# Quantise-and-transpose pipeline of the first stage: even chunks transposed in fp32 and rounded on the way out of PSUM, odd chunks rounded first as before

A Trainium2 kernel in raw Bass, reviewed for correctness before it was run.

## The reference

~~~python
import numpy as np
import jax
import jax.numpy as jnp
def _softmax(x, axis=-1):
    return jax.nn.softmax(x, axis=axis)
def _gelu(x):
    return jax.nn.gelu(x, approximate=True)
def _silu(x):
    return jax.nn.silu(x)
def _sigmoid(x):
    return jax.nn.sigmoid(x)
def _layernorm(x, axis=-1, eps=1e-5):
    m = jnp.mean(x, axis=axis, keepdims=True)
    v = jnp.var(x, axis=axis, keepdims=True)
    return (x - m) / jnp.sqrt(v + eps)
def _scatter_add(tgt, idx, src, axis=0):
    return tgt.at[idx].add(src)
def _segment_sum(src, seg, n):
    return jax.ops.segment_sum(src, seg, n)
kernel_name = 'mk_conv_preact_d2_conv_nchw256_f6e5a5'
def setup_inputs(seed: int = 0):
    np.random.seed(seed)
    _w = jnp.asarray
    def _rec_inputs():
        import jax
        import jax.numpy as jnp
        _gk = jax.random.key(seed)
        x = -0.0006537 + 1.001 * jax.random.normal(jax.random.fold_in(_gk, 1), (1, 256, 96, 96), jnp.float32)
        return x
    x = _rec_inputs()
    def _L0_conv_setup():
        import jax, jax.numpy as jnp
        import numpy as np
        CUTOFF = 0.05
        def _freq_filter(x_chw, filter_type):
            x = jax.lax.stop_gradient(x_chw)
            C, H, W = x.shape
            a = jnp.abs(x)
            mn = a.min(axis=(1, 2), keepdims=True)
            ptp = a.max(axis=(1, 2), keepdims=True) - mn
            q = jnp.floor(255.0 * (a - mn) / ptp)
            f = jnp.fft.fftshift(jnp.fft.fft2(q), axes=(-2, -1))
            crow, ccol = (H // 2, W // 2)
            dr, dc = (int(CUTOFF * crow), int(CUTOFF * ccol))
            m = jnp.zeros((H, W), dtype=q.dtype)
            m = m.at[crow - dr:crow + dr, ccol - dc:ccol + dc].set(1.0)
            if filter_type == 'low_pass':
                m = 1.0 - m
            out = jnp.abs(jnp.fft.ifft2(jnp.fft.ifftshift(f * m, axes=(-2, -1))))
            return out.astype(x_chw.dtype)
        def _conv1x1(x, w, b):
            return jnp.einsum('oc,bchw->bohw', w, x) + b[None, :, None, None]
        key = jax.random.key(seed)
        ks = jax.random.split(key, 7)
        B, C, H, W = (1, 256, 96, 96)
        fuse = jax.random.normal(ks[0], (B, C, H, W), dtype=jnp.float32)
        s = 1.0 / np.sqrt(C)
        Wq = jax.random.normal(ks[1], (C, C), dtype=jnp.float32) * s
        bq = jax.random.normal(ks[2], (C,), dtype=jnp.float32) * 0.01
        Wk = jax.random.normal(ks[3], (C, C), dtype=jnp.float32) * s
        bk = jax.random.normal(ks[4], (C,), dtype=jnp.float32) * 0.01
        Wv = jax.random.normal(ks[5], (C, C), dtype=jnp.float32) * s
        bv = jax.random.normal(ks[6], (C,), dtype=jnp.float32) * 0.01
        return {'fuse': fuse, 'Wq': Wq, 'bq': bq, 'Wk': Wk, 'bk': bk, 'Wv': Wv, 'bv': bv}
    _L0_conv_all = _L0_conv_setup()
    _L0_conv_in = {k: v for k, v in _L0_conv_all.items() if k in ('Wq', 'bq', 'Wk', 'bk', 'Wv', 'bv', )}
    del _L0_conv_all
    def _L1_conv_setup():
        import jax, jax.numpy as jnp
        import numpy as np
        K = 4
        def grid_sample_bilinear_zeros(img, grid):
            b, c, H, W = img.shape
            h, w = (grid.shape[1], grid.shape[2])
            ix = (grid[..., 0] + 1.0) * (W * 0.5) - 0.5
            iy = (grid[..., 1] + 1.0) * (H * 0.5) - 0.5
            x0 = jnp.floor(ix)
            y0 = jnp.floor(iy)
            wx1 = ix - x0
            wx0 = 1.0 - wx1
            wy1 = iy - y0
            wy0 = 1.0 - wy1
            x0i = x0.astype(jnp.int32)
            y0i = y0.astype(jnp.int32)
            x1i = x0i + 1
            y1i = y0i + 1
            imgf = img.reshape(b, c, H * W)
            N = h * w
            def gather(xi, yi, wgt):
                valid = (xi >= 0) & (xi < W) & (yi >= 0) & (yi < H)
                xc = jnp.clip(xi, 0, W - 1)
                yc = jnp.clip(yi, 0, H - 1)
                idx = (yc * W + xc).reshape(b, 1, N)
                g = jnp.take_along_axis(imgf, jnp.broadcast_to(idx, (b, c, N)), axis=2)
                wv = (wgt * valid.astype(img.dtype)).reshape(b, 1, N)
                return g * wv
            out = gather(x0i, y0i, wx0 * wy0) + gather(x1i, y0i, wx1 * wy0) + gather(x0i, y1i, wx0 * wy1) + gather(x1i, y1i, wx1 * wy1)
            return out.reshape(b, c, h, w)
        key = jax.random.key(seed)
        ks = jax.random.split(key, 8)
        b, c, h, w = (8, 256, 96, 96)
        out_ch = 256
        x = jax.random.normal(ks[0], (b, c, h, w), dtype=jnp.float32)
        Wc = jax.random.normal(ks[1], (out_ch, c), dtype=jnp.float32) * 0.02
        bc = jax.random.normal(ks[2], (out_ch,), dtype=jnp.float32) * 0.02
        Woff = jax.random.normal(ks[3], (K, 2, c), dtype=jnp.float32) * 0.02
        boff = jax.random.normal(ks[4], (K, 2), dtype=jnp.float32) * 0.02
        Wwt = jax.random.normal(ks[5], (K, c), dtype=jnp.float32) * 0.02
        bwt = jax.random.normal(ks[6], (K,), dtype=jnp.float32) * 0.02
        return {'x': x, 'Wc': Wc, 'bc': bc, 'Woff': Woff, 'boff': boff, 'Wwt': Wwt, 'bwt': bwt}
    _L1_conv_all = _L1_conv_setup()
    _L1_conv_in = {k: v for k, v in _L1_conv_all.items() if k in ('Wc', 'bc', 'Woff', 'boff', 'Wwt', 'bwt', )}
    del _L1_conv_all
    return {
        "x": x,
        "L0_conv_Wq": _L0_conv_in["Wq"],
        "L0_conv_bq": _L0_conv_in["bq"],
        "L0_conv_Wk": _L0_conv_in["Wk"],
        "L0_conv_bk": _L0_conv_in["bk"],
        "L0_conv_Wv": _L0_conv_in["Wv"],
        "L0_conv_bv": _L0_conv_in["bv"],
        "L1_conv_Wc": _L1_conv_in["Wc"],
        "L1_conv_bc": _L1_conv_in["bc"],
        "L1_conv_Woff": _L1_conv_in["Woff"],
        "L1_conv_boff": _L1_conv_in["boff"],
        "L1_conv_Wwt": _L1_conv_in["Wwt"],
        "L1_conv_bwt": _L1_conv_in["bwt"],
    }
def reference(x, L0_conv_Wq, L0_conv_bq, L0_conv_Wk, L0_conv_bk, L0_conv_Wv, L0_conv_bv, L1_conv_Wc, L1_conv_bc, L1_conv_Woff, L1_conv_boff, L1_conv_Wwt, L1_conv_bwt):
    import jax
    import jax.numpy as jnp
    def _L0_conv_ref(fuse, Wq, bq, Wk, bk, Wv, bv):
        import jax, jax.numpy as jnp
        import numpy as np
        CUTOFF = 0.05
        def _freq_filter(x_chw, filter_type):
            x = jax.lax.stop_gradient(x_chw)
            C, H, W = x.shape
            a = jnp.abs(x)
            mn = a.min(axis=(1, 2), keepdims=True)
            ptp = a.max(axis=(1, 2), keepdims=True) - mn
            q = jnp.floor(255.0 * (a - mn) / ptp)
            f = jnp.fft.fftshift(jnp.fft.fft2(q), axes=(-2, -1))
            crow, ccol = (H // 2, W // 2)
            dr, dc = (int(CUTOFF * crow), int(CUTOFF * ccol))
            m = jnp.zeros((H, W), dtype=q.dtype)
            m = m.at[crow - dr:crow + dr, ccol - dc:ccol + dc].set(1.0)
            if filter_type == 'low_pass':
                m = 1.0 - m
            out = jnp.abs(jnp.fft.ifft2(jnp.fft.ifftshift(f * m, axes=(-2, -1))))
            return out.astype(x_chw.dtype)
        def _conv1x1(x, w, b):
            return jnp.einsum('oc,bchw->bohw', w, x) + b[None, :, None, None]
        B, C, H, W = fuse.shape
        scale = 1.0 / C ** 0.5
        FQ = jnp.broadcast_to(_freq_filter(fuse[0], 'high_pass'), fuse.shape)
        FK = jnp.broadcast_to(_freq_filter(fuse[0], 'low_pass'), fuse.shape)
        fuse_Query = _conv1x1(FQ, Wq, bq).reshape(B, C, H * W)
        fuse_Q_mask = fuse_Query.reshape(B * H, C * W)
        fuse_Query_t = jnp.transpose(fuse_Query, (0, 2, 1))
        fuse_Key = _conv1x1(FK, Wk, bk).reshape(B, C, H * W)
        Fuse_Q_mask = jnp.max(fuse_Q_mask, axis=0, keepdims=True)
        mask_KQ = jnp.einsum('bnc,bcm->bnm', fuse_Query_t, fuse_Key) * scale
        mask_KQ = jax.nn.softmax(mask_KQ, axis=0)
        mask_KQ = jnp.max(mask_KQ, axis=1)
        mask_KQ = mask_KQ.reshape(-1, W)
        mask_KQ = jnp.max(mask_KQ, axis=-1, keepdims=True)
        mask = (mask_KQ @ Fuse_Q_mask).reshape(B, C, H, W)
        fuse_Value = _conv1x1(fuse, Wv, bv)
        return fuse_Value + fuse_Value * mask
    def _L1_conv_ref(x, Wc, bc, Woff, boff, Wwt, bwt):
        import jax, jax.numpy as jnp
        import numpy as np
        K = 4
        def grid_sample_bilinear_zeros(img, grid):
            b, c, H, W = img.shape
            h, w = (grid.shape[1], grid.shape[2])
            ix = (grid[..., 0] + 1.0) * (W * 0.5) - 0.5
            iy = (grid[..., 1] + 1.0) * (H * 0.5) - 0.5
            x0 = jnp.floor(ix)
            y0 = jnp.floor(iy)
            wx1 = ix - x0
            wx0 = 1.0 - wx1
            wy1 = iy - y0
            wy0 = 1.0 - wy1
            x0i = x0.astype(jnp.int32)
            y0i = y0.astype(jnp.int32)
            x1i = x0i + 1
            y1i = y0i + 1
            imgf = img.reshape(b, c, H * W)
            N = h * w
            def gather(xi, yi, wgt):
                valid = (xi >= 0) & (xi < W) & (yi >= 0) & (yi < H)
                xc = jnp.clip(xi, 0, W - 1)
                yc = jnp.clip(yi, 0, H - 1)
                idx = (yc * W + xc).reshape(b, 1, N)
                g = jnp.take_along_axis(imgf, jnp.broadcast_to(idx, (b, c, N)), axis=2)
                wv = (wgt * valid.astype(img.dtype)).reshape(b, 1, N)
                return g * wv
            out = gather(x0i, y0i, wx0 * wy0) + gather(x1i, y0i, wx1 * wy0) + gather(x0i, y1i, wx0 * wy1) + gather(x1i, y1i, wx1 * wy1)
            return out.reshape(b, c, h, w)
        b, c, h, w = x.shape
        proj = jnp.einsum('bchw,oc->bohw', x, Wc) + bc[None, :, None, None]
        flows = jnp.einsum('bchw,koc->kbohw', x, Woff) + boff[:, None, :, None, None]
        flows = jnp.transpose(flows, (0, 1, 3, 4, 2))
        logits = jnp.einsum('bchw,kc->bkhw', x, Wwt) + bwt[None, :, None, None]
        weights = jax.nn.softmax(logits, axis=1)
        gy, gx = jnp.meshgrid(jnp.arange(h, dtype=x.dtype), jnp.arange(w, dtype=x.dtype), indexing='ij')
        base = jnp.stack((gx, gy), axis=-1)
        vgrid = base[None, None] + flows
        vx = 2.0 * vgrid[..., 0] / max(w - 1, 1) - 1.0
        vy = 2.0 * vgrid[..., 1] / max(h - 1, 1) - 1.0
        vgrid_scaled = jnp.stack((vx, vy), axis=-1)
        feats = jax.vmap(lambda g: grid_sample_bilinear_zeros(proj, g))(vgrid_scaled)
        out = jnp.einsum('kbohw,bkhw->bohw', feats, weights)
        return out
    def _gn(v, G=32, eps=1e-5):
        B_, C_, H_, W_ = v.shape
        g = v.reshape(B_, G, C_ // G, H_, W_)
        m = jnp.mean(g, axis=(2, 3, 4), keepdims=True)
        s = jnp.var(g, axis=(2, 3, 4), keepdims=True)
        return ((g - m) / jnp.sqrt(s + eps)).reshape(v.shape)
    def _ln_c(v, eps=1e-6):
        m = jnp.mean(v, axis=1, keepdims=True)
        s = jnp.var(v, axis=1, keepdims=True)
        return (v - m) / jnp.sqrt(s + eps)
    def _ln_t(v, eps=1e-5):
        m = jnp.mean(v, axis=-1, keepdims=True)
        s = jnp.var(v, axis=-1, keepdims=True)
        return (v - m) / jnp.sqrt(s + eps)
    def _to_tokens(v):
        B_, C_, H_, W_ = v.shape
        return v.reshape(B_, C_, H_ * W_).transpose(0, 2, 1)
    def _from_tokens(t, like):
        B_, C_, H_, W_ = like.shape
        return t.transpose(0, 2, 1).reshape(B_, C_, H_, W_)
    x = x + _L0_conv_ref(_gn(x), L0_conv_Wq, L0_conv_bq, L0_conv_Wk, L0_conv_bk, L0_conv_Wv, L0_conv_bv)
    x = x + _L1_conv_ref(_gn(x), L1_conv_Wc, L1_conv_bc, L1_conv_Woff, L1_conv_boff, L1_conv_Wwt, L1_conv_bwt)
    return x
_drawn_inputs = setup_inputs
def setup_inputs(seed=0):
    import zlib
    import numpy as np
    out = dict(_drawn_inputs(seed))
    spreads = {}
    factors = {'L0_conv_bq': 200.0,
     'L0_conv_bv': 5.404,
     'L1_conv_Wc': 37.951,
     'L1_conv_bc': 200.0,
     'L1_conv_Woff': 38.835,
     'L1_conv_boff': 64.0,
     'L1_conv_Wwt': 49.393,
     'L1_conv_bwt': 200.0}
    for name, (base, spread) in spreads.items():
        noise = np.random.default_rng([zlib.crc32(name.encode()), seed]).standard_normal(out[name].shape)
        drawn = base * np.exp(spread * noise) if base else spread * noise
        out[name] = jnp.asarray(drawn.astype(out[name].dtype))
    for name, factor in factors.items():
        out[name] = (out[name] * factor).astype(out[name].dtype)
    return out
~~~

## The kernel before

This version passed the check below.

Parts that the change does not touch are left out, as marked.

~~~python
import itertools
from contextlib import ExitStack
import numpy as np
import concourse.bass as bass
from concourse import mybir
F32 = mybir.dt.float32
BF16 = mybir.dt.bfloat16
F32R = mybir.dt.float32r
U32 = mybir.dt.uint32
ALU = mybir.AluOpType
ACT = mybir.ActivationFunctionType
AX_X = mybir.AxisListType.X
ds = bass.ds
P = 128
C, H, W = 256, 96, 96
HW = H * W
CB = C // P
NT = HW // P
GROUPS = 32
PER_GROUP = C // GROUPS
EPS = 1e-5
HEADS = 4
NFLOW = 3 * HEADS
NPROJ = C + NFLOW
LEVELS = 255.0
ROUND = 1.5 * 2.0 ** 23
CHUNK = 512
NCH = HW // CHUNK
QCH = 768
NQ = HW // QCH
QT = QCH // P
CUT = int(0.05 * (H // 2))
SPLITS = 3
ROWS = 32
STACK = SPLITS * ROWS
BLOCKS = 8
THIRD = HW // 3
THIRD_TILES = THIRD // P
def bf16_bits(a):
    u = np.ascontiguousarray(a, np.float32).view(np.uint32).astype(np.uint64)
    return ((u + 0x7FFF + ((u >> 16) & 1)) >> 16).astype(np.uint16)
def from_bits(b):
    return (b.astype(np.uint32) << 16).view(np.float32)
def split3(a):
    out = []
    for _ in range(SPLITS):
        out.append(bf16_bits(a.astype(np.float32)))
        a = a - from_bits(out[-1])
    return out
def high_bits(a):
    u = a.astype(np.float32).view(np.uint32).astype(np.uint64)
    return (((u + 0x7FF + ((u >> 12) & 1)) >> 12) << 12).astype(np.uint32).view(np.float32)
def shape_constants():
    freqs = range(-CUT, CUT)
# ... lines 55 to 58 left out
    def phase(ab):
        return 2 * np.pi * ((ab[0] * yy + ab[1] * xx) % W) / W
    fns = [np.cos(phase(f)) for f in alone] + [np.sin(phase(f)) for f in alone]
    fns += [np.cos(phase(f)) for f in pairs] + [np.sin(phase(f)) for f in pairs] + [np.ones(HW)]
# ... lines 63 to 72 left out
    for s in range(SPLITS):
        for to in range(3):
            for j in range(n):
                sel[s * ROWS + j, 0, to * ROWS + j] = 2.0 if 2 * n_a <= j < 2 * n_a + 2 * n_p else 1.0
            for j in range(n_a):
                sel[s * ROWS + j, 1, to * ROWS + n_a + j] = 1.0
# ... lines 79 to 90 left out
    grid[..., 1:2 * HEADS:2] = (gy * (H / (H - 1.0)) - 0.5)[:, :, None]
    return {
        "ana": ana, "syn": syn, "sel": sel, "group": group,
        "pick": bf16_bits(pick), "grid": grid,
        "ident": np.eye(P, dtype=np.float32), "identb": bf16_bits(np.eye(P)),
    }
def build(nc, x, WqT, bq, WvT, bv, WpT, bp, out):
# ... lines 98 to 101 left out
    table = nc.dram_tensor("table", (HW + W, 2 * C), F32, kind="Internal").ap()
    with ExitStack() as ctx:
        def sb(name, shape, dt=F32):
            return ctx.enter_context(nc.sbuf_tensor(name, shape, dt))
        def sem(name):
            return ctx.enter_context(nc.semaphore(name))
        ps = ctx.enter_context(nc.psum_tensor("ps", [P, 8, CHUNK], F32))
        xs = sb("xs", [P, CB, HW])
        ident = sb("ident", [P, P])
        identb = sb("identb", [P, P], BF16)
        group = sb("group", [P, P])
        small = sb("small", [P, 256])
# ... lines 114 to 121 left out
        def column(name, n=1):
            if name not in col:
                col[name] = (sum(w for _, w in col.values()), n)
            a, w = col[name]
            return small[:, a:a + w]
        for nme in ("mean", "var", "rstd", "nmr", "mg", "mn", "sc", "bvp", "mean1", "var1", "rstd1", "nmr1"):
            column(nme, CB)
# ... lines 129 to 133 left out
        with ExitStack() as c0:
            def sb0(name, shape, dt=F32):
                return c0.enter_context(nc.sbuf_tensor(name, shape, dt))
# ... lines 137 to 139 left out
            mask = pick_mask[:, 3 * C // 2:].bitcast(BF16)
            wq = sb0("wq", [P, CB, C])
            wvs = sb0("wvs", [P, CB, C])
            bqs = sb0("bqs", [P, C], BF16)
            ones = sb0("ones", [P, P], BF16)
            with ExitStack() as c1:
                def sb1(name, shape, dt=F32):
                    return c1.enter_context(nc.sbuf_tensor(name, shape, dt))
                ana = sb1("ana", [P, NT, P], BF16)
                wv = sb1("wv", [P, CB, C])
                stats = sb1("stats", [P, CB, NCH, 6])
                mxs = sb1("mxs", [P, CB, NQ])
                mns = sb1("mns", [P, CB, NQ])
                a_ring = [sb1(f"a_ring{i}", [P, QCH]) for i in range(2)]
                t_ring = [sb1(f"t_ring{i}", [P, QCH]) for i in range(2)]
                u_ring = [sb1(f"u_ring{i}", [P, QCH], BF16) for i in range(2)]
                bq_parts = sb1("bq_parts", [3, 3 * P])
                bq3 = sb1("bq3", [3, C])
                bq_rest, bq_sum, bq_row = (t_ring[1][0:3, i * C:(i + 1) * C] for i in range(3))
                bqp = [bq_parts[:, i * P:(i + 1) * P].bitcast(BF16) for i in range(3)]
                qt_ring = [sb1(f"qt_ring{i}", [P, QT, P], BF16) for i in range(2)]
                PIECES = 6
                x_landed = [[sem(f"x_landed{t}{i}") for i in range(PIECES)] for t in range(CB)]
                w_landed = sem("w_landed")
                ana_landed = sem("ana_landed")
                c_landed = sem("c_landed")
                bq_landed = sem("bq_landed")
                stats_done = sem("stats_done")
                mean_in = sem("mean_in")
                mean_out = sem("mean_out")
                var_in = sem("var_in")
# ... lines 171 to 176 left out
                bvp_ready = sem("bvp_ready")
                abs_ready = sem("abs_ready")
                abs_free = sem("abs_free")
                minmax_done = sem("minmax_done")
                scale_ready = sem("scale_ready")
                a_seen = sem("a_seen")
                bias_step = sem("bias_step")
                u_ready = sem("u_ready")
                transposed = sem("transposed")
                qt_ready = sem("qt_ready")
                qt_free = sem("qt_free")
                v_psum = sem("v_psum")
                v_free = sem("v_free")
                cst_ready = sem("cst_ready")
                def q_psum(slot):
                    return ps[:, 2 * slot, 0:QCH // 2].bitcast(BF16)
                PRE_CHUNKS = NQ
                PRE = CB * PRE_CHUNKS
                FOURS = NQ // 4
                assert NCH - PRE_CHUNKS == CB * FOURS
                with nc.Block(no_gpsimd_drain=True) as block:
                    @block.sync
                    def _(sp):
                        n = HW // PIECES
                        for t in range(CB):
                            for i in range(PIECES):
                                sp.dma_start(xs[:, t, i * n:(i + 1) * n], x_c[t][:, i * n:(i + 1) * n]) \
                                    .then_inc(x_landed[t][i], 16)
                                if t == 0 and i == 0:
                                    sp.dma_start(group[:, :], k_["group"]).then_inc(c_landed, 16)
                                    sp.dma_start(ident[:, :], k_["ident"]).then_inc(c_landed, 16)
                        sp.dma_start(wv[:, :, :], WvT.rearrange("(t p) n -> p t n", p=P)).then_inc(w_landed, 16)
                        sp.dma_start(column("bvp"), bv).then_inc(w_landed, 16)
                        sp.dma_start(ana[:, :, :], k_["ana"].bitcast(BF16)).then_inc(ana_landed, 16)
                        sp.dma_start(identb[:, :], k_["identb"].bitcast(BF16)).then_inc(bq_landed, 16)
                        sp.dma_start(wq[:, :, :], WqT.rearrange("(t p) n -> p t n", p=P)).then_inc(bq_landed, 16)
                        sp.dma_start(wp[:, :, :], WpT.rearrange("(t p) n -> p t n", p=P)).then_inc(bq_landed, 16)
                        sp.dma_start(pick, k_["pick"].bitcast(BF16)).then_inc(bq_landed, 16)
                        for r in range(3):
                            sp.dma_start(bq3[r:r + 1, :], bq.rearrange("(a n) -> a n", a=1)).then_inc(bq_landed, 16)
                        sp.dma_start(column("eye3")[0:3, :], k_["ident"][0:3, 0:3]).then_inc(bq_landed, 16)
                        sp.wait_ge(bq_landed, 16 * 8)
                        sp.wait_ge(ana_landed, 16)
                    @block.vector
                    def _(dve):
                        V = nc.vector
# ... lines 223 to 256 left out
                        for t in range(CB):
                            with dve.Fori(0, NQ // 2) as j:
                                for u in range(2):
                                    dve.wait_ge(abs_ready, j * 2 + (t * NQ + u + 1))
                                    V.tensor_reduce(mxs[:, t, ds(j * 2 + u, 1)], a_ring[u][:, :], AX_X, ALU.max) \
                                        .then_inc(minmax_done, 1)
                                    V.tensor_reduce(mns[:, t, ds(j * 2 + u, 1)], a_ring[u][:, :], AX_X, ALU.min) \
                                        .then_inc(abs_free, 1)
                            dve.wait_ge(minmax_done, NQ * (t + 1))
                            dve.wait_ge(abs_free, NQ * (t + 1))
                            one = slice(t, t + 1)
                            link(dve, V.tensor_reduce(column("mx_")[:, one], mxs[:, t, :], AX_X, ALU.max))
                            link(dve, V.tensor_reduce(column("mn")[:, one], mns[:, t, :], AX_X, ALU.min))
                            link(dve, V.tensor_tensor(column("ptp")[:, one], column("mx_")[:, one], column("mn")[:, one],
                                                      ALU.subtract))
                            link(dve, V.reciprocal(column("rp")[:, one], column("ptp")[:, one]))
                            link(dve, V.tensor_scalar(column("sc")[:, one], column("rp")[:, one],
                                                      LEVELS * (1 + 2.0 ** -22), None, ALU.mult))
                            link(dve, V.scalar_tensor_tensor(column("less_mn")[:, one], column("ptp")[:, one],
                                                             -(0.5 - 2.0 ** -16) / (LEVELS * (1 + 2.0 ** -22)),
                                                             column("mn")[:, one], ALU.mult, ALU.subtract))
                            dve.sem_inc(scale_ready, 1)
                        dve.sem_inc(u_ready, 2)
                        def rounded(n, u):
                            dve.wait_ge(abs_free, n + (CB * NQ + 1))
                            dve.wait_ge(transposed, n + 1)
                            V.tensor_scalar(u_ring[u][:, :], t_ring[u][:, :], ROUND, -ROUND,
                                            ALU.add, ALU.add).then_inc(u_ready, 1)
                        def q_out(n, u):
                            dve.wait_ge(transposed, n + 3)
                            dve.wait_ge(qt_free, n + 1)
                            V.tensor_copy(qt_ring[u][:, :, :].rearrange("p a b -> p (a b)"), q_psum(u)).then_inc(qt_ready, 1)
                        rounded(0, 0)
                        rounded(1, 1)
                        with dve.Fori(1, CB * NQ // 2) as j:
                            for u in range(2):
                                q_out(j * 2 + (u - 2), u)
                                rounded(j * 2 + u, u)
                        for u in range(2):
                            q_out(CB * NQ - 2 + u, u)
                    @block.gpsimd
                    def _(pool):
                        G = nc.gpsimd
                        done = [0]
                        def chain(ins):
                            done[0] += 1
                            ins.then_inc(bias_step, 1)
                            pool.wait_ge(bias_step, done[0])
                        pool.wait_ge(bq_landed, 16 * 8)
                        pool.wait_ge(cst_ready, 4)
                        chain(G.tensor_copy(bqp[0], bq3[:, :]))
                        chain(G.tensor_tensor(bq_rest, bq3[:, :], bqp[0], ALU.subtract))
                        chain(G.tensor_copy(bqp[1], bq_rest))
                        chain(G.tensor_tensor(bq_rest, bq_rest, bqp[1], ALU.subtract))
                        chain(G.tensor_copy(bqp[2], bq_rest))
                        for i in range(3):
                            o = bq_row if i else bq_sum
                            chain(G.tensor_scalar(o, bqp[i], column("eye3")[0:3, i:i + 1], 0.0, ALU.mult, ALU.add))
                            if i:
                                chain(G.tensor_tensor(bq_sum if i == 1 else bqs[0:3, :], bq_sum, bq_row, ALU.add))
                        for t in range(CB):
                            chain(G.tensor_scalar(wp[:, t, C:C + 2 * HEADS], wp[:, t, C:C + 2 * HEADS], W / (W - 1.0), 0.0, ALU.mult, ALU.add))
                        for t in range(CB):
                            pool.wait_ge(scale_ready, t + 1)
                            with pool.Fori(0, NQ // 2) as j:
                                for u in range(2):
                                    n = j * 2 + (t * NQ + u)
                                    pool.wait_ge(abs_ready, n + (CB * NQ + 1))
                                    pool.wait_ge(u_ready, n + 1)
                                    pool.sem_inc(a_seen, 1)
                                    nc.gpsimd.tensor_scalar(t_ring[u][:, :], a_ring[u][:, :], column("less_mn")[:, t:t + 1],
                                                            column("sc")[:, t:t + 1], ALU.add, ALU.mult).then_inc(abs_free, 1)
                    @block.scalar
                    def _(act):
                        S = nc.scalar
                        act.wait_ge(std_in, 1)
                        S.activation(column("std"), column("var"), ACT.Sqrt).then_inc(std_out, 1)
                        def absolute(t, j, u):
                            S.activation(a_ring[u][:, :], xs[:, t, ds(j * (2 * QCH) + u * QCH, QCH)], ACT.Abs,
                                         scale=column("rstd")[:, t:t + 1], bias=column("nmr")[:, t:t + 1]).then_inc(abs_ready, 1)
                        def v_out(n, chunk, ob, slot):
                            act.wait_ge(v_psum, n + 1)
                            S.activation(v[:, ob, ds(chunk * CHUNK, CHUNK)], ps[:, 4 + slot, :], ACT.Identity,
                                         bias=column("bvp")[:, ob:ob + 1]).then_inc(v_free, 1)
                        half = NQ // 2
                        act.wait_ge(norm_ready, 1)
                        absolute(0, 0, 0)
                        absolute(0, 0, 1)
                        act.wait_ge(bvp_ready, 1)
                        for t in range(CB):
                            with act.Fori(0, half - 1) as j:
                                for u in range(2):
                                    n = j * 2 + (t * NQ + u)
                                    act.wait_ge(abs_free, n + 1)
                                    absolute(t, j + 1, u)
                                    v_out(n, j + t * half, u, u)
                            for u in range(2):
                                n = (t + 1) * NQ - 2 + u
                                act.wait_ge(abs_free, n + 1)
                                absolute((t + 1) % CB, 0, u)
                                v_out(n, n // 2, u, u)
                        def two_steps(t, pair):
                            nxt = (t, pair + 1) if pair + 1 < half else (t + 1, 0)
                            for u in range(2):
                                act.wait_ge(abs_free, t * NQ + 2 * pair + u + CB * NQ + 1)
                                absolute(nxt[0], nxt[1], u)
                        for i in range(CB * FOURS):
# ... lines 364 to 371 left out
                    def _(pe):
                        T = nc.tensor
# ... lines 374 to 385 left out
                        m.then_inc(bvp_out, 1)
                        pe.wait_ge(wvs_ready, CB)
                        pe.sem_inc(v_free, 2)
                        pe.sem_inc(transposed, 2)
                        pe.sem_inc(qt_free, 2)
                        def v_unit(n, chunk, ob):
                            pe.wait_ge(v_free, n + 1)
                            for kb in range(CB):
                                m = T.matmul(ps[:, 4 + ob, :], wvs[:, kb, ob * P:(ob + 1) * P],
                                             xs[:, kb, ds(chunk * CHUNK, CHUNK)], start=kb == 0, stop=kb == CB - 1)
                            m.then_inc(v_psum, 1)
                        with pe.Fori(0, PRE // 2) as j:
                            for u in range(2):
                                v_unit(j * 2 + u, j, u)
                        pe.wait_ge(ana_landed, 16)
                        def turn(n, u):
                            pe.wait_ge(u_ready, n + 3)
                            for i in range(QT):
                                m = T.transpose(q_psum(u)[:, i * P:(i + 1) * P], u_ring[u][:, i * P:(i + 1) * P], identb[:, :])
                            m.then_inc(transposed, 1)
                        def v_quarter(n, chunk, i):
                            if i == 0:
                                pe.wait_ge(v_free, n + 2)
                            h, kb = i // 2, i % 2
                            m = T.matmul(ps[:, 4, h * (CHUNK // 2):(h + 1) * (CHUNK // 2)], wvs[:, kb, 0:P],
                                         xs[:, kb, ds(chunk * CHUNK + h * (CHUNK // 2), CHUNK // 2)], start=kb == 0, stop=kb == 1)
                            if i == 3:
                                m.then_inc(v_psum, 1)
                        def four_steps(t, j, last=False):
                            for i in range(4):
                                u = i % 2
                                n = j * 4 + (t * NQ + i)
                                if not (last and i == 3):
                                    turn(n + 1, 1 - u)
                                v_quarter(j + (PRE + t * FOURS), j + (PRE_CHUNKS + t * FOURS), i)
                                pe.wait_ge(qt_ready, n + 1)
                                for k in range(QT):
                                    m = T.matmul(coef_psum(t), ana[:, ds(j * (4 * QT) + (i * QT + k), 1), :]
                                                 .rearrange("p a n -> p (a n)"),
                                                 qt_ring[u][:, k, :], start=False, stop=False, skip_group_check=True)
                                m.then_inc(qt_free, 1)
                        def coef_psum(t):
                            return ps[:, 6, t * P:(t + 1) * P]
                        def nothing(t, start):
                            T.matmul(coef_psum(t), mask[:, 0:P], mask[:, 0:P], start=start, stop=not start, skip_group_check=True)
                        pe.wait_ge(cst_ready, 4)
                        pe.wait_ge(bq_landed, 16 * 8)
                        turn(0, 0)
                        for t in range(CB):
                            nothing(t, True)
                            with pe.Fori(0, FOURS - (t == CB - 1)) as j:
                                four_steps(t, j)
                            if t == CB - 1:
                                four_steps(t, FOURS - 1, last=True)
                            nothing(t, False)
            with ExitStack() as c3:
                SLOTS = 3
                stage_all = sb0("stage", [P, SLOTS, 4 * C])
                stage = [[stage_all[:, i, h * 2 * C:(h + 1) * 2 * C].rearrange("p (a c) -> p a c", a=2) for h in range(2)]
                         for i in range(SLOTS)]
                stats = sb0("stats1", [P, CB, NCH, 6])
                ones_row = sb0("ones_row", [P, P])
                bias_row = sb0("bias_row", [1, NPROJ])
                grid = sb0("grid", [P, NT, NFLOW])
                zeros = sb0("zeros", [W, C])[:, :]
                ROUNDS = NCH // 3
                TPC = CHUNK // P
                LAG = 4
                def chunk_of(n):
                    return n % 3 * ROUNDS + n // 3
                def columns(n):
                    return slice(chunk_of(n) * CHUNK, (chunk_of(n) + 1) * CHUNK)
                with ExitStack() as c2:
                    def sb2(name, shape, dt=F32):
                        return c2.enter_context(nc.sbuf_tensor(name, shape, dt))
# ... lines 461 to 496 left out
                EARLY_V = [(12, 5), (13, 7)]
                STEP_V = [(14, 6), (15, 7), (16, 6), (17, 7)]
                LATE_V = EARLY_V + STEP_V
                def late_v_of(n):
                    return max(0, chunk_of(n) - LATE_V[0][0] + 1)
                def spread_banks(n):
                    return (6, 7) if n < NCH - 3 else ((0, 1), (2, 3), (4, 5))[n - (NCH - 3)]
                def sb3(name, shape, dt=F32):
                    return c3.enter_context(nc.sbuf_tensor(name, shape, dt))
                QUAD = 4 * C
                FLOWS = slice(C, C + 2 * HEADS)
                HEADS_COLS = slice(C, NPROJ)
                SKIP = float(2 ** 20)
                PAIRS = NT // 2
                ON_DVE = [[(k, q) for k in range(HEADS) for q in range(n[k])] for n in ((3, 3, 2, 2), (3, 2, 2, 2))]
                ON_PE = [[(k, q) for k in range(HEADS) for q in range(4) if (k, q) not in mine] for mine in ON_DVE]
                ND = [len(mine) for mine in ON_DVE]
                NP = [len(mine) for mine in ON_PE]
                HALF = 5
                TURNS = []
                for t in range(NT + 1):
                    rest = [(t - 1, n) for n in range(HALF, ND[(t - 1) % 2])] if t > 0 else []
                    first = [(t, n) for n in range(HALF)] if t < NT else []
                    both = itertools.zip_longest(rest, first)
                    TURNS.append([a for two in both for a in two if a is not None])
                PLACE = {a: i for i, a in enumerate(itertools.chain(*TURNS))}
                SIZES = [2, 4, 6] + [12] * 5
                MOST = max(SIZES)
                FIRST = [sum(SIZES[:g]) for g in range(len(SIZES))]
                assert sum(SIZES) == NT
                GROUP_OF = [g for g, n in enumerate(SIZES) for _ in range(n)]
                UP_FRONT = 3
                FLOWS_AHEAD = 20
# ... lines 530 to 547 left out
                DIAGS = 4
                assert max(NP) < 8
                MORE = 4
# ... lines 551 to 554 left out
                DONE_PAIRS = QUAD // (2 * P)
                DONE_GROUPS = PAIRS // DONE_PAIRS
                places += [xs[:, cb, i * QUAD:(i + 1) * QUAD] for i in range(DONE_GROUPS) for cb in range(CB)]
                FIRST_DONE = len(places) - DONE_GROUPS * CB
                JOINS = [2 * DONE_PAIRS * i + 22 for i in range(DONE_GROUPS)]
# ... lines 560 to 610 left out
                PE_SUM, DVE_SUM, TURNED, PROJECT = (0, 1), 2, (3, 4), (5, 6)
                def flow_bank(g):
                    return (1, 4, 5)[g] if g < UP_FRONT else 7
                def added_by(t, n):
                    return PLACE[t, n] + 1
                def last_of_head(t, k):
                    return max(n for n, (head, _) in enumerate(ON_DVE[t % 2]) if head == k)
                def diags_by(t):
                    return (t // 2) * sum(NP) + sum(NP[:t % 2 + 1])
                with nc.Block(no_gpsimd_drain=True) as block:
                    @block.sync
# ... lines 622 to 645 left out
                    @block.gpsimd
                    def _(pool):
                        def synthesis(n):
                            nc.gpsimd.dma_start(syn_ring[n % 2][:, :], k_["syn"][:, columns(n)]).then_inc(syn_landed[n % 2], 16)
                        synthesis(0)
                        synthesis(1)
                        nc.gpsimd.memset(zeros, 0.0).then_inc(zeros_ready, 1)
                        pool.wait_ge(grid_landed, 32)
                        nc.gpsimd.tensor_scalar(bias_row[:, FLOWS], bias_row[:, FLOWS], W / (W - 1.0), 0.0, ALU.mult, ALU.add) \
                            .then_inc(bias_row_ready, 1)
                        for n in range(NCH + LAG):
                            if n + 2 < NCH:
                                pool.wait_ge(parts_ready, 2 * n + 2)
                                synthesis(n + 2)
                            if n < LAG:
                                continue
                            pool.wait_ge(y_ready, n - LAG + 1)
                            here = columns(n - LAG)
                            for cb in range(CB):
# ... lines 665 to 667 left out
                        for u in range(len(stored)):
                            pool.wait_ge(stored[u], 64 * (NCH // len(stored)))
                        pool.wait_ge(edges_stored, 32)
                        pool.wait_ge(more_filled, 1)
                        for t in range(NT):
                            if t in FIRST:
                                pool.wait_ge(index_ready, GROUP_OF[t] + 1)
                            for k in range(HEADS):
                                a = place_of[t, k]
                                if earlier[t, k]:
                                    pool.wait_ge(added, added_by(earlier[t, k][0], last_of_head(*earlier[t, k])))
                                    pool.wait_ge(combined, earlier[t, k][0] + 1)
                                elif a >= FIRST_DONE:
                                    pool.wait_ge(written[(a - FIRST_DONE) // CB], 16 * DONE_PAIRS)
                                nc.gpsimd.indirect_dma_start(places[a], None, table,
                                                             bass.IndirectOffsetOnAxis(ap=index[:, t, k:k + 1], axis=0),
# ... lines 684 to 686 left out
                    def _(dve):
                        V = nc.vector
# ... lines 689 to 709 left out
                        def fold(r):
# ... lines 711 to 714 left out
                            for t in range(1, 3):
                                so_far = part[0] if t == 1 else m_f[:, :, :]
                                cut = 3 * t % BLOCKS
                                V.tensor_tensor(m_f[:, :, cut:BLOCKS], so_far[:, :, cut:BLOCKS], part[t][:, :, 0:BLOCKS - cut],
# ... lines 719 to 739 left out
                        for n in range(NCH):
                            if n >= 1:
                                maxima(n - 1, 1)
                            if n >= 3 and n % 3 == 0:
                                fold(n // 3 - 1)
                            if n >= LAG:
# ... lines 746 to 786 left out
                        def pairs_of(a, i):
                            return a.rearrange("p t (k c) -> p t k c", c=2)[:, :, :, i]
                        def locate(g):
                            n, t0 = SIZES[g], FIRST[g]
# ... lines 791 to 796 left out
                            link(dve, V.tensor_scalar(low[:, r, :], at, -0.5, 0.0, ALU.add, ALU.max))
                            link(dve, V.tensor_scalar(base[:, r, :], low[:, r, :], W - 2.0, ROUND, ALU.min, ALU.add))
                            link(dve, V.tensor_scalar(low[:, r, :], base[:, r, :], 1.0, -ROUND, ALU.mult, ALU.add))
                            V.tensor_tensor(off[:, r, :], low[:, r, :], at, ALU.subtract).then_inc(off_ready, 1)
                            V.scalar_tensor_tensor(row[:, r, :], pairs_of(low[:, r, :], 1), float(W), pairs_of(low[:, r, :], 0),
# ... lines 802 to 849 left out
                        def add(t, n):
# ... lines 851 to 854 left out
                            if n == ND[i] - 1:
                                if p >= 2:
                                    dve.wait_ge(turned, p - 1)
                                to = sums[p % 2][:, i, :]
                            else:
                                to = ps[:, DVE_SUM, i * C:(i + 1) * C]
                            corner, weight = places[place_of[t, k]][:, q * C:(q + 1) * C], weights[:, t, k, q:q + 1]
                            if n == 0:
                                if p >= 1:
                                    dve.wait_ge(added, added_by(t - 2, ND[i] - 1))
                                V.tensor_scalar(to, corner, weight, None, ALU.mult).then_inc(added, 1)
                            else:
                                dve.wait_ge(added, added_by(t, n - 1))
                                V.scalar_tensor_tensor(to, corner, weight, ps[:, DVE_SUM, i * C:(i + 1) * C],
# ... lines 869 to 903 left out
                    def _(act):
                        S = nc.scalar
# ... lines 906 to 924 left out
                        def leave(n, h):
                            act.wait_ge(x1_turned, 2 * n + h + 1)
                            if h == 0 and n >= SLOTS:
                                act.wait_ge(stored[n % SLOTS], 64 * (n // SLOTS))
                            S.copy(stage[n % SLOTS][h].rearrange("p a c -> p (a c)"), ps[:, 6 + h, :]).then_inc(stage_ready, 1)
# ... lines 930 to 935 left out
                        for n in range(NCH):
                            if n + 1 < NCH:
                                for cb in range(CB):
                                    square(n + 1, cb)
                            if n >= 3 and n % 3 == 0:
                                mask_out(n // 3 - 1)
                            for h in range(2):
# ... lines 943 to 966 left out
                        def diags(t):
# ... lines 968 to 971 left out
                            for n, (k, q) in enumerate(ON_PE[t % 2]):
                                S.activation(diag[t % DIAGS][n], ident[:, :], ACT.Copy, scale=weights[:, t, k, q:q + 1]) \
                                    .then_inc(diag_ready, 1)
                        def diag_sums(t):
                            if t >= DIAGS:
                                act.wait_ge(projected, (t - DIAGS) // 2 + 1)
                            S.activation(diag_sum[t % DIAGS], ident[:, :], ACT.Copy, scale=wsum[:, t:t + 1]).then_inc(sum_ready, 1)
                        def keep(p):
                            act.wait_ge(turned, p + 1)
# ... lines 981 to 1001 left out
                    def _(pe):
                        T = nc.tensor
# ... lines 1004 to 1031 left out
                        def mask_turn(r):
                            pe.wait_ge(m_ready, r + 1)
                            o = ps[0:SPLITS * BLOCKS, 5, 0:CHUNK // 2].bitcast(BF16)
                            for i in range(TPC):
                                m = T.transpose(o[:, i * P:(i + 1) * P], m_p[:, i, :, :].rearrange("p s b -> p (s b)"), identb[:, :])
                            m.then_inc(m_turned, 1)
                        def spread(n):
                            pe.wait_ge(mask_ready, n // 3 + 1)
                            if 2 <= n < NCH - 3:
                                pe.wait_ge(stage_ready, 2 * (n - 2) + 2)
                            elif n == 1:
                                pe.wait_ge(y_ready, 1)
                            elif n == 0:
                                pe.wait_ge(late_v_out, len(LATE_V))
                            for cb in range(CB):
                                m = T.matmul(ps[:, spread_banks(n)[cb], :], pick[:, n % 3, cb * P:(cb + 1) * P], mask,
                                             start=True, stop=True)
                            m.then_inc(mask_psum, 1)
                        def turn(n):
                            pe.wait_ge(x1_ready, 2 * n + 2)
                            if n + 1 < NCH - 3:
                                pe.wait_ge(y_ready, n + 2)
                            for h in range(2):
                                if n >= NCH - 4:
                                    pe.wait_ge(stage_ready, 2 * (n - 1) + h + 1)
                                for a in range(2):
                                    for cb in range(CB):
                                        at = chunk_of(n) * CHUNK + (2 * h + a) * P
                                        m = T.transpose(ps[:, 6 + h, a * C + cb * P:a * C + (cb + 1) * P],
                                                        xs[:, cb, at:at + P], ident[:, :])
                                m.then_inc(x1_turned, 1)
                        v_unit(0)
# ... lines 1064 to 1173 left out
def kernel(**inputs):
# ... lines 1175 to 1187 left out
    for name, a in laid.items():
        a = np.ascontiguousarray(a)
        arrays[f"in_{name}_dram"] = a
        args.append(nc.dram_tensor(f"in_{name}_dram", a.shape, _mybir.dt.from_np(a.dtype), kind="ExternalInput").ap())
    args.append(nc.dram_tensor("out_0_dram", (1, C, H, W), _mybir.dt.from_np(np.dtype("float32")),
# ... lines 1193 to 1197 left out
~~~

## The change

The change takes work off the Vector engine in the loop that quantises |x| and turns it for the Fourier-coefficient matmuls. For even chunks the tensor engine now transposes the unrounded fp32 `t_ring[0]` with `ident` into a two-bank PSUM area, and the copy out of PSUM does the rounding to bf16 in the same instruction. Odd chunks keep the separate rounding into a bf16 tile, now the single `u_odd`. The semaphores are recounted to match: `u_ready` counts odd chunks only, and `transposed` tells GpSimd when `t_ring[0]` is free.

~~~diff
--- before.py
+++ after.py
@@ -151,9 +151,9 @@
                 mxs = sb1("mxs", [P, CB, NQ])
                 mns = sb1("mns", [P, CB, NQ])
                 a_ring = [sb1(f"a_ring{i}", [P, QCH]) for i in range(2)]
                 t_ring = [sb1(f"t_ring{i}", [P, QCH]) for i in range(2)]
-                u_ring = [sb1(f"u_ring{i}", [P, QCH], BF16) for i in range(2)]
+                u_odd = sb1("u_odd", [P, QCH], BF16)
                 bq_parts = sb1("bq_parts", [3, 3 * P])
                 bq3 = sb1("bq3", [3, C])
                 bq_rest, bq_sum, bq_row = (t_ring[1][0:3, i * C:(i + 1) * C] for i in range(3))
                 bqp = [bq_parts[:, i * P:(i + 1) * P].bitcast(BF16) for i in range(3)]
@@ -188,9 +188,11 @@
                 v_psum = sem("v_psum")
                 v_free = sem("v_free")
                 cst_ready = sem("cst_ready")
                 def q_psum(slot):
-                    return ps[:, 2 * slot, 0:QCH // 2].bitcast(BF16)
+                    if slot == 0:
+                        return ps[:, 0:2, :].rearrange("p b n -> p (b n)")[:, 0:QCH]
+                    return ps[:, 2, 0:QCH // 2].bitcast(BF16)
                 PRE_CHUNKS = NQ
                 PRE = CB * PRE_CHUNKS
                 FOURS = NQ // 4
                 assert NCH - PRE_CHUNKS == CB * FOURS
@@ -275,24 +277,26 @@
                             link(dve, V.scalar_tensor_tensor(column("less_mn")[:, one], column("ptp")[:, one],
                                                              -(0.5 - 2.0 ** -16) / (LEVELS * (1 + 2.0 ** -22)),
                                                              column("mn")[:, one], ALU.mult, ALU.subtract))
                             dve.sem_inc(scale_ready, 1)
-                        dve.sem_inc(u_ready, 2)
-                        def rounded(n, u):
+                        dve.sem_inc(u_ready, 1)
+                        def rounded(n):
                             dve.wait_ge(abs_free, n + (CB * NQ + 1))
                             dve.wait_ge(transposed, n + 1)
-                            V.tensor_scalar(u_ring[u][:, :], t_ring[u][:, :], ROUND, -ROUND,
-                                            ALU.add, ALU.add).then_inc(u_ready, 1)
+                            V.tensor_scalar(u_odd[:, :], t_ring[1][:, :], ROUND, -ROUND, ALU.add, ALU.add).then_inc(u_ready, 1)
                         def q_out(n, u):
                             dve.wait_ge(transposed, n + 3)
                             dve.wait_ge(qt_free, n + 1)
-                            V.tensor_copy(qt_ring[u][:, :, :].rearrange("p a b -> p (a b)"), q_psum(u)).then_inc(qt_ready, 1)
-                        rounded(0, 0)
-                        rounded(1, 1)
+                            o = qt_ring[u][:, :, :].rearrange("p a b -> p (a b)")
+                            if u == 0:
+                                V.tensor_scalar(o, q_psum(u), ROUND, -ROUND, ALU.add, ALU.add).then_inc(qt_ready, 1)
+                            else:
+                                V.tensor_copy(o, q_psum(u)).then_inc(qt_ready, 1)
+                        rounded(1)
                         with dve.Fori(1, CB * NQ // 2) as j:
-                            for u in range(2):
-                                q_out(j * 2 + (u - 2), u)
-                                rounded(j * 2 + u, u)
+                            q_out(j * 2 - 2, 0)
+                            q_out(j * 2 - 1, 1)
+                            rounded(j * 2 + 1)
                         for u in range(2):
                             q_out(CB * NQ - 2 + u, u)
                     @block.gpsimd
                     def _(pool):
@@ -321,9 +325,12 @@
                             with pool.Fori(0, NQ // 2) as j:
                                 for u in range(2):
                                     n = j * 2 + (t * NQ + u)
                                     pool.wait_ge(abs_ready, n + (CB * NQ + 1))
-                                    pool.wait_ge(u_ready, n + 1)
+                                    if u == 0:
+                                        pool.wait_ge(transposed, n + 1)
+                                    else:
+                                        pool.wait_ge(u_ready, j + (t * NQ // 2 + 1))
                                     pool.sem_inc(a_seen, 1)
                                     nc.gpsimd.tensor_scalar(t_ring[u][:, :], a_ring[u][:, :], column("less_mn")[:, t:t + 1],
                                                             column("sc")[:, t:t + 1], ALU.add, ALU.mult).then_inc(abs_free, 1)
                     @block.scalar
@@ -397,12 +404,17 @@
                         with pe.Fori(0, PRE // 2) as j:
                             for u in range(2):
                                 v_unit(j * 2 + u, j, u)
                         pe.wait_ge(ana_landed, 16)
-                        def turn(n, u):
-                            pe.wait_ge(u_ready, n + 3)
+                        def turn_even(n):
+                            pe.wait_ge(abs_free, n + (CB * NQ + 1))
                             for i in range(QT):
-                                m = T.transpose(q_psum(u)[:, i * P:(i + 1) * P], u_ring[u][:, i * P:(i + 1) * P], identb[:, :])
+                                m = T.transpose(q_psum(0)[:, i * P:(i + 1) * P], t_ring[0][:, i * P:(i + 1) * P], ident[:, :])
+                            m.then_inc(transposed, 1)
+                        def turn_odd(half):
+                            pe.wait_ge(u_ready, half + 2)
+                            for i in range(QT):
+                                m = T.transpose(q_psum(1)[:, i * P:(i + 1) * P], u_odd[:, i * P:(i + 1) * P], identb[:, :])
                             m.then_inc(transposed, 1)
                         def v_quarter(n, chunk, i):
                             if i == 0:
                                 pe.wait_ge(v_free, n + 2)
@@ -414,10 +426,12 @@
                         def four_steps(t, j, last=False):
                             for i in range(4):
                                 u = i % 2
                                 n = j * 4 + (t * NQ + i)
-                                if not (last and i == 3):
-                                    turn(n + 1, 1 - u)
+                                if u == 0:
+                                    turn_odd(j * 2 + (t * NQ + i) // 2)
+                                elif not (last and i == 3):
+                                    turn_even(n + 1)
                                 v_quarter(j + (PRE + t * FOURS), j + (PRE_CHUNKS + t * FOURS), i)
                                 pe.wait_ge(qt_ready, n + 1)
                                 for k in range(QT):
                                     m = T.matmul(coef_psum(t), ana[:, ds(j * (4 * QT) + (i * QT + k), 1), :]
@@ -429,9 +443,9 @@
                         def nothing(t, start):
                             T.matmul(coef_psum(t), mask[:, 0:P], mask[:, 0:P], start=start, stop=not start, skip_group_check=True)
                         pe.wait_ge(cst_ready, 4)
                         pe.wait_ge(bq_landed, 16 * 8)
-                        turn(0, 0)
+                        turn_even(0)
                         for t in range(CB):
                             nothing(t, True)
                             with pe.Fori(0, FOURS - (t == CB - 1)) as j:
                                 four_steps(t, j)
~~~

## The check

The check is the build for the chip, then a run in the instruction-level simulator with its race detector on. The run must end, and the outputs must be finite and agree with the reference within bounds. The ways it can end:

A. it passes
B. a data race: two accesses to the same memory (SBUF, PSUM or DRAM) that nothing orders, a PSUM bank conflict among them
C. a semaphore race: a wait that different increments can meet, or an increment or clear that is not ordered with a wait and can change what the wait sees
D. deadlock or hang: instructions wait on each other for ever, whether the build finds the cycle, the simulator stops, or the run times out
E. NaN or inf turns up in an output or on the way
F. wrong values: finite, but they differ from the reference by more than the check allows
G. a read of memory that was never written or still holds another tile's data, or an access out of bounds
H. the build refuses the kernel: no space, an operand or instruction that the hardware rules do not allow, or a check of the builder such as low-precision accumulation
I. the chip stops the program with an error

## The review, before the run

Constants: NQ = 12, CB = 2, QT = 6, so there are 24 chunks in each of two passes over `a_ring`.

**PSUM shape.** `q_psum(0)` is 768 fp32 columns over banks 0 and 1. Transposes i = 0..3 fill bank 0 and i = 4, 5 fill bank 1, so none straddles a bank. One read over two banks is allowed on trn2, as the Trainium skill's "Advanced Engine Details and Errata" states. Slot 1 uses bank 2, the V matmuls use 4 and 5, and the coefficients use 6. Input and output of the even transpose are both fp32.

**Reuse of `q_psum`.** `turn_even` no longer waits on a Vector rounding. On PE, `turn_even(n + 1)` follows step n−1's `pe.wait_ge(qt_ready, n)`, so `q_out(n - 1, 0)` has finished. The same argument covers slot 1. Safe.

**`u_ready`.** It starts at 1, and `rounded(2h+1)` brings it to h+2. `turn_odd(h)` waits for h+2, and the pool waits for h+1 before refilling `t_ring[1]`. The final total is 13, and the last `turn_odd(11)` wants 13. Safe.

**`transposed`.** It starts at 2, and turn n makes it n+3. The pool's n+1 means turn n−2 is done, so `t_ring[0]` is free. `rounded(n)` at n+1 means `u_odd` is free. Safe.

**Deadlock.** Walking chunks 0 to 4 and the tail (22, 23, with the last even turn skipped), every wait has an earlier producer. No cycle found.

**Numerics.** The same two fp32 adds are applied after a transpose that only moves data, and the bf16 output is as before. Safe.

**`ident`.** It is loaded under `c_landed` together with `group`. The PE wait is not shown but is probably for both.

**`abs_free`: least trust.** Two engines increment it. The Vector engine adds 24 in the min/max pass, then the pool adds one per chunk. Intermediate values are waited on, so the pool's first increment must come after Vector's 24th.

Previously the pool's `pool.wait_ge(u_ready, n + 1)` enforced that at n = 0. `dve.sem_inc(u_ready, 2)` sits after `dve.wait_ge(abs_free, NQ * (t + 1))` for both t. Now chunk 0 takes the branch `pool.wait_ge(transposed, n + 1)`, that is ≥ 1. PE's early `pe.sem_inc(transposed, 2)` meets it before the V matmuls even start.

The pool's remaining gates at n = 0 are these:
- `scale_ready` ≥ 1, which Vector gives after t = 0, when only 12 of its increments are done.
- `abs_ready` ≥ 25, which is ACT's `absolute((t + 1) % CB, 0, u)` with t = 1, u = 0. That waited only for `abs_free` ≥ 23.

So the pool can process `a_ring[0]` and raise `abs_free` from 23 to 24 while Vector is still reducing chunk 23 in `a_ring[1]`. Two waits for 24 can then be met by the wrong increment:
- ACT's `act.wait_ge(abs_free, n + 1)` with n = 23, which then overwrites `a_ring[1]` under Vector's min reduction.
- Vector's `dve.wait_ge(abs_free, NQ * (t + 1))` with t = 1, after which it reduces `mns[:, 1, :]` with its last column unfinished. The Trainium skill's "VectorE: DVE Perf Modes" says that engine order alone does not make such a read safe.

The timing is close. From `abs_free` = 23, Vector needs two 768-element reductions, about 1.7 µs. ACT needs about 0.9 µs and the pool somewhat less than 1 µs after that. No shown line orders them: `a_seen` is an increment by the pool, and `cst_ready` and `bq_landed` are awaited earlier.

The pool's second chunk waits `u_ready` ≥ 1, which again follows all 24. Only the first increment is loose, and waits for 25 or more are unambiguous.

A detector that asks which increments can meet a wait should report `abs_free`. One that follows only the observed order might report the `a_ring[1]` or `mns` access, or nothing.

Chances: A 11%, B 15%, C 66%, D 2%, E 0.5%, F 2%, G 1%, H 2%, I 0.5%.

Forecast: C

## The result

The version failed with a semaphore race.

~~~text
SemaphoreRace: DVE (I-238) waits for semaphore $129 abs_free >= 24, which can be met by DVE (I-231) (incremented it to 24) and also by Pool (I-330) (incremented it to 25): on hardware the wait may pass after either.
~~~

## The repair

A later version passed the same check. Against the failing version:

~~~diff
--- before.py
+++ after.py
@@ -315,19 +315,19 @@
                         chain(G.tensor_copy(bqp[2], bq_rest))
                         for i in range(3):
                             o = bq_row if i else bq_sum
                             chain(G.tensor_scalar(o, bqp[i], column("eye3")[0:3, i:i + 1], 0.0, ALU.mult, ALU.add))
                             if i:
                                 chain(G.tensor_tensor(bq_sum if i == 1 else bqs[0:3, :], bq_sum, bq_row, ALU.add))
                         for t in range(CB):
                             chain(G.tensor_scalar(wp[:, t, C:C + 2 * HEADS], wp[:, t, C:C + 2 * HEADS], W / (W - 1.0), 0.0, ALU.mult, ALU.add))
                         for t in range(CB):
-                            pool.wait_ge(scale_ready, t + 1)
+                            pool.wait_ge(scale_ready, CB)
                             with pool.Fori(0, NQ // 2) as j:
                                 for u in range(2):
                                     n = j * 2 + (t * NQ + u)
                                     pool.wait_ge(abs_ready, n + (CB * NQ + 1))
                                     if u == 0:
                                         pool.wait_ge(transposed, n + 1)
                                     else:
                                         pool.wait_ge(u_ready, j + (t * NQ // 2 + 1))
                                     pool.sem_inc(a_seen, 1)
~~~

## Why

`abs_free` counts increments from two engines. During the min/max pass the Vector engine adds 24, one per min reduction (`V.tensor_reduce(mns[:, t, ds(j * 2 + u, 1)], ...).then_inc(abs_free, 1)`, CB * NQ = 24). After that the pool adds one per quantised chunk. A wait for 24 means "the min/max pass is over" only if no pool increment can come before the 24th Vector one.

**What ordered them before.** For chunk 0 the pool waited for `scale_ready` ≥ 1, `abs_ready` ≥ 25 and `u_ready` ≥ 1. The first `u_ready` increment, `dve.sem_inc(u_ready, 2)`, stood after the t loop. It therefore came after `dve.wait_ge(abs_free, NQ * (t + 1))` had passed at t = 1, that is at 24.

**What the change removed.** For u = 0 the pool now waits with `pool.wait_ge(transposed, n + 1)`. At n = 0 this is `transposed` ≥ 1, which PE's `pe.sem_inc(transposed, 2)` meets before the V matmuls start, without waiting for the min/max pass to end. Two gates remain:

- `scale_ready` ≥ 1 is given after t = 0, when 12 of the Vector increments are done.
- `abs_ready` ≥ 25 is given by ScalarE's 25th Abs. That one asked `abs_free` for 23 and no more (`act.wait_ge(abs_free, n + 1)` with n = 22).

So the pool's first increment is ordered after the 23rd Vector increment and not after the 24th. Either can take the count from 23 to 24.

**The message.** Only one Vector wait asks for 24: `dve.wait_ge(abs_free, NQ * (t + 1))` at t = 1. In the simulated run the Vector reduction (I-231) came first and made 24. The pool (I-330) made 25, which is its first increment, chunk 0. The checker objects because nothing forces that order.

ScalarE's wait at n = 23 also asks for 24 and was exposed in the same way. The message does not name it.

**The repair.** One line changes: `pool.wait_ge(scale_ready, CB)` replaces `pool.wait_ge(scale_ready, t + 1)`. `scale_ready` reaches 2 only at the second `dve.sem_inc(scale_ready, 1)`, which the Vector engine issues after its wait for 24 has passed. The pool's first increment therefore follows that wait. A count of 24 now always includes all 24 Vector increments, so ScalarE's wait is unambiguous too.

This is a cure and not a silencing, because it restores an order the hardware will keep. It adds no cycle: the Vector min/max pass waits on ScalarE's Abs chunks and its own increments, ScalarE's loop there also waits on PE's V matmuls, and none of these needs anything from the pool's quantising loop. It also costs no overlap against the version before the change, whose `u_ready` gate held the pool until after the same point. At t = 1 the wait is already met.

**Lines with nothing to do with it.** The two-bank `q_psum(0)`, `turn_even`, `turn_odd`, the rounding in `q_out`, `u_odd`, and the `u_ready` recount all stay as they were in the version that passed. The odd-chunk wait `pool.wait_ge(u_ready, j + (t * NQ // 2 + 1))` was also sound, since `u_ready` rises only after the t loop.

**Not settled.** The run does not show the pool winning, so what the kernel would have computed then is not run. Whether the checker would also have reported ScalarE's wait is not shown.

## On a chip

It could do harm on a chip, though only if the pool's first chunk finishes before the Vector engine's last min reduction: ScalarE's wait for 24 then passes early and its next Abs can overwrite `a_ring[1]` while that reduction still reads it, so the minimum for the second block of channels may be wrong. This rests on the code and on the Trainium skill's "Trainium Architecture — The Big Picture", which says that the engines run in parallel and are ordered only by semaphores. How often the pool would win is not run; in the simulator the Vector engine won.

## The review in hindsight

The review forecast C and named the right semaphore, wait and rival increment. The deciding step was asking what `pool.wait_ge(u_ready, n + 1)` had enforced at n = 0 beyond its buffer, and then putting numbers to the gates left: `scale_ready` ≥ 1 after 12 increments and `abs_ready` ≥ 25 after only 23. From that it said the pool could raise `abs_free` from 23 to 24, and it listed the Vector wait the tool later named.

One consequence is overstated. The review says that Vector, let through early, "reduces `mns[:, 1, :]` with its last column unfinished". Between the last min reduction and the reduction of `mns` stands the `mx_` reduction over `mxs`. The page it cites reports that, in the cases measured, one intervening Vector operation removes the stale read. The overwrite of `a_ring[1]` by ScalarE, which the review also gave, is the stronger harm. The forecast did not depend on this.

## What to carry to other kernels

When a change replaces a wait, list everything the old wait ordered and not only the buffer it seemed to guard; check the first trip in particular, where a preset count can make the new wait pass at once. When two engines increment one semaphore and intermediate values are waited on, prove that no such wait can be met by different increments; here that means that the second engine's first increment follows the first engine's last. A run in which the increments happen to arrive in the intended order does not prove it.
